# A change to a kernel

A Trainium2 kernel in raw Bass. Each change is traced through the code before it is run; then its result is given, and at the end why.

## The inputs

From the reference program:

~~~python
kernel_name = 'mk_flamingo_gated_d2_seqx_r8_421dc9'
~~~

The reference program's inputs, by name, type and shape:

~~~text
x: float32 [4, 256, 256]
ctx_1024: float32 [4, 256, 128]
mask_BxS2_bf1: bool [4, 256]
g_xattn: float32 [2]
g_ffn: float32 [2]
L0_xattn_in_proj_w: float32 [256, 128]
L0_xattn_conv_w: float32 [256, 1, 4]
L0_xattn_conv_b: float32 [256]
L0_xattn_x_proj_w: float32 [40, 256]
L0_xattn_dt_proj_w: float32 [256, 8]
L0_xattn_dt_proj_b: float32 [256]
L0_xattn_A_log: float32 [256, 16]
L0_xattn_D: float32 [256]
L0_ffn_gate_w: float32 [64, 256]
L0_ffn_wg: float32 [64, 256, 96]
L0_ffn_wu: float32 [64, 256, 96]
L0_ffn_wd: float32 [64, 96, 256]
L1_xattn_Wq: float32 [256, 2048]
L1_xattn_Wk: float32 [128, 1024]
L1_xattn_Wv: float32 [128, 1024]
L1_xattn_Wo: float32 [2048, 256]
L1_ffn_w1: float32 [1024, 256]
L1_ffn_b1: float32 [1024]
L1_ffn_ln_g: float32 [1024]
L1_ffn_ln_b: float32 [1024]
L1_ffn_w2: float32 [256, 1024]
L1_ffn_b2: float32 [256]
~~~

## The kernel

This version passes the check below. Parts that the changes do not touch are left out, as marked.

~~~python
from contextlib import ExitStack
import concourse.bass as bass
from concourse import mybir
ALU = mybir.AluOpType
ACT = mybir.ActivationFunctionType
AX = mybir.AxisListType
F32 = mybir.dt.float32
F32R = mybir.dt.float32r
BF16 = mybir.dt.bfloat16
I32 = mybir.dt.int32
U32 = mybir.dt.uint32
U8 = mybir.dt.uint8
P = 128
class Chain:
    def __init__(self, engine, sem):
        self.engine, self.sem, self.base, self.n = engine, sem, 0, 0
# ... lines 17 to 19 left out
    def wait(self, back=0):
# ... lines 21 to 24 left out
B, L, H, DM = 4, 256, 256, 128
NT = B * L // P
NS, NCONV, DTR = 16, 4, 8
DT = H // P
E, K, CAP, I = 64, 8, 64, 96
# ... lines 30 to 35 left out
GROUP = 4
RING = 4
NG = E // GROUP
# ... lines 39 to 41 left out
def build_program(nc, t, out):
    with ExitStack() as ctx:
# ... lines 44 to 48 left out
        ps = ctx.enter_context(nc.psum_tensor("ps", [P, 8, 512], F32))
# ... lines 50 to 55 left out
        through = sb("through", [P, P], BF16)
# ... lines 57 to 70 left out
        idx_x = sb("idx_x", [P, NG * 2], I32)
# ... lines 72 to 86 left out
        share = ebuf[:, 6 * H:8 * H].rearrange("p (c e) -> p c e", c=NT)
# ... lines 88 to 130 left out
        mqk, nvo, folded = [], [], []
        for pair, name in ((mqk, "mqk"), (nvo, "nvo")):
# ... lines 133 to 136 left out
        mqk = [m[:].rearrange("p n (a b) -> p n a b", a=2) for m in mqk]
        with ExitStack() as high_scope:
            eo_hi = sb("eo_hi", [P, 2, 2, H], F32R, high_scope)
        w1T = sb("w1T", [P, 2, FI], BF16)
        with ExitStack() as low_scope:
            eo_lo = sb("eo_lo", [P, 2, 2, H], F32R, low_scope)
# ... lines 143 to 148 left out
        results = [xn[:, 4:6, :], xn[:, 6:8, :], pexp[:].rearrange("p (q n) e -> p q (n e)", q=2)]
# ... lines 150 to 171 left out
        slot_tok = spent[:, 1536:1536 + NG * 2]
        slot_share = spent[:, 1568:1568 + 2 * RING].rearrange("p (s q) -> p s q", s=RING)
# ... lines 174 to 182 left out
        def gate_up_slot(g):
            if g == NG - 1:
# ... lines 185 to 192 left out
        G = sb("G", [P, 2, K, H])
# ... lines 194 to 201 left out
        qT = [sb(f"qT{k}", [P, 2, L], F32R) for k in range(2)]
# ... lines 203 to 220 left out
        xnT3 = [sb(f"xnT3_{k}", [P, 2, 2, L], F32R) for k in range(2)]
# ... lines 222 to 270 left out
        d_eo = [sem(f"d_eo{k}") for k in range(3)]
# ... lines 272 to 274 left out
        wabs_ready, summed, wtern_ready = sem("wabs_ready"), sem("summed"), sem("wtern_ready")
        wternT_in_psum, wternT_ready, mask_ready = sem("wternT_in_psum"), sem("wternT_ready"), sem("mask_ready")
        xeT_in_psum, xeT_ready, gu_done = sem("xeT_in_psum"), sem("xeT_ready"), sem("gu_done")
        sg_ready, hg_ready, turned_h = sem("sg_ready"), sem("hg_ready"), sem("turned_h")
        hT_ready, down_done, eo_ready = sem("hT_ready"), sem("down_done"), sem("eo_ready")
        d_gath = [[sem(f"d_gath{cc}{half}") for half in range(2)] for cc in range(2)]
        eo_hi_ready, eo_lo_ready = sem("eo_hi_ready"), sem("eo_lo_ready")
        combined, ve3_ready, rstd3_ready = sem("combined"), sem("ve3_ready"), sem("rstd3_ready")
        xn3_ready, xnT3_in_psum, xnT3_hi, xnT3_ready = (sem("xn3_ready"), sem("xnT3_in_psum"), sem("xnT3_hi"),
                                                        sem("xnT3_ready"))
        c_hi, c_ready, rows_ready = sem("c_hi"), sem("c_ready"), sem("rows_ready")
        q_done, q_hi, q_ready = sem("q_done"), sem("q_hi"), sem("q_ready")
        s_done, s_masked, p_exp, p_inv, p_ready = (sem("s_done"), sem("s_masked"), sem("p_exp"), sem("p_inv"),
                                                   sem("p_ready"))
        pT_in_psum, pT_ready = sem("pT_in_psum"), sem("pT_ready")
        av_done, o_hi, o_ready, o_added = sem("av_done"), sem("o_hi"), sem("o_ready"), sem("o_added")
        x3_ready = sem("x3_ready")
        f_var = [sem("f_var0"), sem("f_var1")]
        f_root = [sem("f_root0"), sem("f_root1")]
        f_q, f_qT_in_psum, f_qT, f_h_done = sem("f_q"), sem("f_qT_in_psum"), sem("f_qT"), sem("f_h_done")
        f_h, f_silu, f_hn, f_scaled = sem("f_h"), sem("f_silu"), sem("f_hn"), sem("f_scaled")
        f_act = sem("f_act")
        f_hq, f_hqT_in_psum, f_hqT, f_y, f_out = (sem("f_hq"), sem("f_hqT_in_psum"), sem("f_hqT"), sem("f_y"),
                                                  sem("f_out"))
        f_mean = sem("f_mean")
        f_front, f_back = sem("f_front"), sem("f_back")
        f_gated, f_rest, f_last = sem("f_gated"), sem("f_rest"), sem("f_last")
        comb_steps, ln_steps = sem("comb_steps"), sem("ln_steps")
        def feeds(slot):
            return [(f, slot - NH * (f + 1)) for f in range(B - 1) if 0 <= slot - NH * (f + 1) <= 27]
        block = ctx.enter_context(nc.Block())
        def wait_count(engine, s, n):
            if not isinstance(n, int) or n > 0:
# ... lines 308 to 313 stand in the diff
        def _(sp_):
            dma = sp_.dma_start
            dma(ctx_tm[:], t["ctx_1024"].rearrange("b (c p) d -> p (b c) d", p=P)).then_inc(d_ctx, 16)
            with nc.allow_non_contiguous_dma(reason="a few hundred values"):
                dma(win[:], t["L0_xattn_in_proj_w"].rearrange("(t p) d -> p t d", p=P)).then_inc(d_win, 16)
                dma(convw[:], t["L0_xattn_conv_w"].rearrange("(t p) a k -> p t (a k)", p=P)).then_inc(d_win, 16)
                dma(xpw[:], t["L0_xattn_x_proj_w"]).then_inc(d_small, 16)
                dma(dtw[:], t["L0_xattn_dt_proj_w"].rearrange("(t p) r -> p t r", p=P)).then_inc(d_small, 16)
                dma(gw_nat[:], t["L0_ffn_gate_w"]).then_inc(d_small, 16)
                dma(convb[:], t["L0_xattn_conv_b"].rearrange("(t p) -> p t", p=P)).then_inc(d_small, 16)
                dma(dtb[:], t["L0_xattn_dt_proj_b"].rearrange("(t p) -> p t", p=P)).then_inc(d_small, 16)
                dma(dskip[:], t["L0_xattn_D"].rearrange("(t p) -> p t", p=P)).then_inc(d_small, 16)
                dma(alog[:], t["L0_xattn_A_log"].rearrange("(t p) n -> p t n", p=P)).then_inc(d_small, 16)
                dma(gates[:, 0:2], t["g_xattn"].partition_broadcast(P)).then_inc(d_small, 16)
                dma(gates[:, 2:4], t["g_ffn"].partition_broadcast(P)).then_inc(d_small, 16)
            dma(x[:], t["x"].rearrange("b (c p) h -> p (b c) h", p=P)).then_inc(d_x, 16)
            dma(mk8[:].rearrange("p b l -> p (b l)"),
                t["mask"].rearrange("b l -> (b l)").partition_broadcast(P)).then_inc(d_mask, 16)
            sp_.wait_ge(zeros_ready, 1)
            dma(xrows[B * L:B * L + 1], zeros[:]).then_inc(d_zero, 16)
            dma(eout[SLOTS:SLOTS + 1], zeros[:, 0:H]).then_inc(d_zero, 16)
            def gate_up_load(g):
                slot = gate_up_slot(g)
                if g == RING:
                    sp_.wait_ge(wqT_in_psum, NKV)
                elif RING < g < NG - 1:
                    sp_.wait_ge(gu_done, g - RING + (g > 2 * RING))
# ... lines 341 to 344 left out
            def down_load(g):
                slot = g % RING if g < NG - 1 else RING
                if RING <= g < NG - 1:
                    sp_.wait_ge(down_done, g - RING + 1)
                dma(down_weights(slot)[0:I], t["L0_ffn_wd"][g * GROUP:g * GROUP + GROUP].rearrange("e i h -> i e h"))\
                    .then_inc(d_w[slot] if g < RING else down_landed[slot][0] if slot < RING else d_ffn, 16)
            for g in range(RING):
                gate_up_load(g)
                down_load(g)
            sp_.wait_ge(d_zero, 32)
            sp_.wait_ge(dt_ready, 2)
            sp_.wait_ge(dtlow_ready, 3)
            sp_.wait_ge(mask_ready, 1)
            dma(wk, t["L1_xattn_Wk"]).then_inc(d_kv, 16)
            dma(wvv, t["L1_xattn_Wv"]).then_inc(d_kv, 16)
            for j in range(2):
                dma(wq[:, :, j, :], t["L1_xattn_Wq"][P * j:P * j + P, :].rearrange("p (g n) -> p g n", g=NKV))\
                    .then_inc(d_qo, 16)
            dma(wo[:], t["L1_xattn_Wo"].rearrange("(h p) n -> p h n", p=P)).then_inc(d_qo, 16)
            gate_up_load(NG - 1)
            down_load(NG - 1)
            for hb in range(2):
                sp_.wait_ge(xn_ready, 4 * hb + 4)
                dma(xrows[512 * hb:512 * hb + 512, 0:H].rearrange("(c p) h -> p c h", p=P),
                    xn[:, 4 * hb:4 * hb + 4, :]).then_inc(d_rows, 16)
                sp_.wait_ge(chosen_ready, 2 * hb + 2)
                dma(xrows[512 * hb:512 * hb + 512, H:].rearrange("(c p) e -> p c e", p=P),
                    share[:, 4 * hb:4 * hb + 4, :]).then_inc(d_rows, 16)
            sp_.wait_ge(mn_done, NKV)
            sp_.wait_ge(d_ffn, 48)
# ... lines 375 to 381 stand in the diff
            for g in range(NG + 2):
                if g < RING:
                    gate_up_load(g + RING + 1)
                elif RING < g < NG - 1 - RING:
                    gate_up_load(g + RING)
                if 0 <= g - 2 < NG - 1 - RING:
                    down_load(g - 2 + RING)
                if g > 1:
                    put(g - 2)
            sp_.wait_ge(down_done, NG)
            sp_.wait_ge(combined, 2)
            for dst, name in ((b1v, "L1_ffn_b1"), (lng, "L1_ffn_ln_g"), (lnb, "L1_ffn_ln_b"), (b2v, "L1_ffn_b2")):
                dma(dst, t[name].partition_broadcast(P)).then_inc(d_kv, 16)
            out_rows = out.rearrange("b (c p) h -> b p c h", p=P)
            for b in range(B):
                if b + 1 < B:
                    sp_.wait_ge(f_out, b + 1)
                    dma(out_rows[b], yb).then_inc(d_out, 16)
            for k in range(2):
                sp_.wait_ge(f_out, B + k)
                dma(out_rows[B - 1][:, k], yb[:, k]).then_inc(d_out, 16)
            sp_.wait_ge(d_out, 16 * B + 16)
            for k in range(3):
                sp_.wait_ge(d_eo[k], 16 * ((NG + 2 - k) // 3))
            sp_.wait_ge(d_zero, 32)
        @block.gpsimd
        def _(pool):
# ... lines 409 to 444 left out
            def normal_rows(c):
                pool.wait_ge(rstd_ready, 2)
                nc.gpsimd.tensor_scalar(xn[:, c, :], x[:, c, :], mv[:, c, 0:1], rstd[:, c:c + 1],
                                        ALU.subtract, ALU.mult).then_inc(xn_ready, 1)
# ... lines 449 to 476 left out
            def take_rows(g):
                if g >= RING:
                    pool.wait_ge(hg_ready, g - RING + 1)
# ... lines 480 to 490 left out
            for g in range(RING, NG):
                take_rows(g)
            def gather(b, cc, k):
                if cc == 0 and k == 0:
# ... lines 495 to 497 left out
                col = K * (2 * b + cc) + k
                nc.gpsimd.indirect_dma_start(
                    G[:, cc, k, :], None, eout,
                    bass.IndirectOffsetOnAxis(ap=idx_g[:, col:col + 1], axis=0),
                    bounds_check=SLOTS, oob_is_err=False).then_inc(d_gath[cc][2 * k // K], 16)
# ... lines 503 to 536 left out
            for k in range(3):
                pool.wait_ge(d_eo[k], 16 * ((NG + 2 - k) // 3))
# ... lines 539 to 585 left out
        def _(act):
# ... lines 587 to 589 left out
            for k in range(2):
                act.wait_ge(ctxT_in_psum, k + 1)
                A(ctxT[:, 2 * k:2 * k + 2, PAD:], bank(k).rearrange("p (b l) -> p b l", b=2), ACT.Copy)\
                    .then_inc(ctxT_ready, 1)
            act.wait_ge(winT_in_psum, 1)
            A(winT[:, 1, 0, :], bank(4)[:, 0:P], ACT.Copy).then_inc(winT_ready, 1)
            act.wait_ge(winT_in_psum, 2)
            A(winT[:, 0], bank(5).rearrange("p (k e) -> p k e", k=NCONV), ACT.Copy).then_inc(winT_ready, 1)
            act.wait_ge(d_small, 144)
            def gate_rows(hb):
                for c in range(4 * hb, 4 * hb + 4):
                    A(sz[:, c, :], x[:, c, :], ACT.Silu, scale=rstd[:, c:c + 1], bias=nmr[:, c:c + 1])
# ... lines 602 to 612 left out
            for rows in (slice(64, 128), slice(0, 32)):
                A(split[rows, :], xdbl[rows, :], ACT.Copy).then_inc(split_high, 1)
            A(tg[:], gates[:], ACT.Tanh).then_inc(tg_ready, 1)
            A(amat[:], alog[:], ACT.Exp).then_inc(tg_ready, 1)
            for d in range(DT):
# ... lines 618 to 620 left out
                A(sp[2 * d + 1][:], sp[2 * d][:], ACT.Exp, scale=-1.0).then_inc(sp_exp, 1)
# ... lines 622 to 627 left out
            def decay(hb, m, j):
# ... lines 629 to 632 left out
                A(bank(d).rearrange("p (b l) -> p b l", b=2)[:, :, 1:],
                  dtv[:, d, 512 * hb:512 * hb + 512].rearrange("p (b l) -> p b l", b=2)[:, :, 1:],
                  ACT.Exp, scale=amat[:, d, bass.ds(2 * m + j // 2, 1)]).then_inc(da_ready, 1)
            def copy_b(hb, m, k):
                act.wait_ge(b_spread, 16 * hb + 2 * m + k + 1)
                wait_count(act, pool_dbu, 32 * hb + 2 * (2 * m + k) - 2)
                A(brow[:, k, :], bank(4), ACT.Copy).then_inc(b_copied, 1)
# ... lines 640 to 644 left out
            def rows_turned(hb, k):
                act.wait_ge(xnT_in_psum, 2 * hb + k + 1)
                A(dtv[:, k, 512 * hb:512 * hb + 512], bank(6 + k if hb else 5), ACT.Copy).then_inc(xnT_ready, 1)
# ... lines 648 to 650 left out
            def take_folded(n):
                g, k = n % NKV, 1 - n // NKV
                act.wait_ge(mn_done, n + 1)
                A((mqk, nvo)[k][0][:, 2 * g:2 * g + 2].rearrange("p a b c -> p (a b c)" if k == 0 else "p a b -> p (a b)"),
                  bank((n + 2) % 4), ACT.Copy)
                A(folded[k][:, 2 * g:2 * g + 2].rearrange("p a b -> p (a b)"), bank((n + 2) % 4), ACT.Copy)\
# ... lines 657 to 674 left out
            for n, k in enumerate((2, 3, 0, 1)):
                act.wait_ge(kvT_in_psum, n + 1)
                dst = (wkT, wvT)[k // 2]
                A(dst[:, 4 * (k % 2):4 * (k % 2) + 4, :].rearrange("p a b -> p (a b)"), bank(k), ACT.Copy)\
# ... lines 679 to 687 left out
            def turned_wq(g):
# ... lines 689 to 691 left out
                A(wqT[:, g % 2].rearrange("p a b -> p (a b)"), bank(6 + g % 2), ACT.Copy).then_inc(wqT_ready, 1)
            turned_wq(0)
            for g in range(NKV):
                if g + 1 < NKV:
                    turned_wq(g + 1)
                if g == 1:
                    act.wait_ge(idx_in_psum, 1)
                    act.wait_ge(cum_read, 2)
                    A(pos, counts, ACT.Copy).then_inc(pos_ready, 1)
                if g == 5:
                    act.wait_ge(idx_in_psum, 2)
                take_folded(NKV + g)
            def turn(g):
                act.wait_ge(xeT_in_psum, g + 1)
                wait_count(act, gu_done, g - 1)
                A(xeT[:, g % 2].rearrange("p q k c -> p (q k c)"), bank(g % 2), ACT.Copy).then_inc(xeT_ready, 1)
            def gate(g):
                act.wait_ge(gu_done, g + 1)
                wait_count(act, hg_ready, g - 1)
                A(sg[:, g % 2], bank(2 + g % 2)[:, 0:4 * I].rearrange("p (q i) -> p q i", q=2)[:, :, 0:I], ACT.Silu)\
                    .then_inc(sg_ready, 1)
            def turned_rows(g):
                act.wait_ge(turned_h, g + 1)
                wait_count(act, down_done, g - 1)
                A(hT[:, g % 2, :], ps[0:I, 6, 0:2 * P], ACT.Copy).then_inc(hT_ready, 1)
            def take_out(g):
                act.wait_ge(down_done, g + 1)
                act.wait_ge(hg_ready, g + 1)
                wait_count(act, d_eo[g % 3], 16 * (g // 3))
                wait_count(act, eo_lo_ready, g - 1)
                for q in range(2):
                    last = A(results[g % 3][:, q, :], ps[:, 4 + g % 2, H * q:H * q + H], ACT.Copy,
                             scale=slot_share[:, g % RING, q:q + 1])
                last.then_inc(eo_ready, 1)
# ... lines 726 to 731 stand in the diff
            for g in range(NG):
                if g + 2 < NG:
                    turn(g + 2)
                if g + 1 < NG:
                    gate(g + 1)
# ... lines 737 to 743 stand in the diff
                dst = w1T[:, k, :] if k < 2 else w2T[:, 4 * k - 8:4 * k - 4, :].rearrange("p a b -> p (a b)")
                A(dst, bank((k + 1) % 4).bitcast(BF16), ACT.Copy).then_inc(wternT_ready, 1)
            def context_high(b):
                wait_count(act, s_done, NH * (b - 1))
                A(cT[0][:, b % 2], ctxT[:, b, PAD:], ACT.Copy).then_inc(c_hi, 1)
            def context_rows(b):
# ... lines 750 to 762 stand in the diff
                wait_count(act, p_ready, i - 1)
                for tt in range(2):
                    last = A(pr[:, h % 2, tt, :], sneg[:, h % 2, tt, :], ACT.Exp, scale=-1.0,
                             bias=smin[:, h % 2, tt:tt + 1], accum_out=psum_[:, h % 2, tt:tt + 1])
                last.then_inc(p_exp, 1)
            def turned_p(b, h):
                i = NH * b + h
                act.wait_ge(pT_in_psum, i + 1)
                wait_count(act, av_done, i - 1)
                A(pT[:, h % 2].rearrange("p a b -> p (a b)"), bank(4), ACT.Copy).then_inc(pT_ready, 1)
            def o_high(b, h):
                i = NH * b + h
                act.wait_ge(av_done, i + 1)
                wait_count(act, o_added, i - 1)
                A(oT[0][:, h % 2], bank(3 + 2 * (h % 2))[:, 0:L], ACT.Copy).then_inc(o_hi, 1)
            def preload(at, function):
                A(spare_act[:, at:at + 1], mhalf[:, 0:1], function)
            def turned(f):
                act.wait_ge(f_qT_in_psum, f + 1)
                A(xqT, bank(2).bitcast(BF16)[:, 0:2 * H], ACT.Copy).then_inc(f_qT, 1)
            def silu(f, k):
                act.wait_ge(f_h, 2 * f + k + 1)
                wait_count(act, f_act, 6 * f)
                A(tanhs[k], hbuf[:, k, :], ACT.Tanh, scale=0.5).then_inc(f_silu, 1)
            def gelu(f, k):
                act.wait_ge(f_gated, 2 * f + k + 1)
                A(hbuf[:, k, :], hbuf[:, k, :], ACT.Gelu, scale=0.5, accum_out=fsum[:, k:k + 1]).then_inc(f_act, 1)
# ... lines 790 to 798 left out
            def turned_hidden(f, k):
                act.wait_ge(f_hqT_in_psum, 2 * f + k + 1)
                A(hqT[:, FI * k:FI * k + FI], bank(7 - 5 * k).bitcast(BF16), ACT.Copy).then_inc(f_hqT, 1)
            def tail_turned(k):
                act.wait_ge(f_qT_in_psum, B + k)
                A(xqT[:, H * k:H * k + H], bank(k).bitcast(BF16)[:, 0:H], ACT.Copy).then_inc(f_qT, 1)
            def tail_tanh(k, n):
                act.wait_ge(f_h, 2 * B - 2 + 2 * k + n + 1)
                act.wait_ge(f_act, 6 * B - 6)
                A(tanhs[k][:, 512 * n:512 * n + 512], hbuf[:, k, 512 * n:512 * n + 512], ACT.Tanh, scale=0.5)\
                    .then_inc(f_silu, 1)
            def tail_gelu(k, n):
                act.wait_ge(f_gated, 2 * B - 2 + 2 * k + n + 1)
                part = hbuf[:, k, 512 * n:512 * n + 512]
                A(part, part, ACT.Gelu, scale=0.5, accum_out=fhalf[:, k, n:n + 1]).then_inc(f_act, 1)
            def tail_deviation(k):
                act.wait_ge(f_mean, B + k)
                act.wait_ge(f_act, 6 * B - 6 + 3 * k + 2)
                A(squared, hbuf[:, k, :], ACT.Square, bias=fmean[:, k:k + 1], accum_out=fdev[:, k:k + 1])\
                    .then_inc(f_act, 1)
            def tail_squares(k):
                act.wait_ge(f_hn, 2 * B - 2 + k + 1)
                act.wait_ge(f_act, 6 * B + k)
                A(squared, hbuf[:, k, :], ACT.Square, accum_out=fsq[:, k:k + 1]).then_inc(f_act, 1)
            def tail_rounded(n):
                act.wait_ge(f_scaled, 2 * B - 2 + n + 1)
                A(hq[:, 512 * n:512 * n + 512], hbuf[:, 0, 512 * n:512 * n + 512], ACT.Copy, bias=-MAGIC)\
                    .then_inc(f_hq, 1)
            def tail_turned_hidden(n):
                act.wait_ge(f_hqT_in_psum, 2 * B - 2 + n + 1)
# ... lines 829 to 837 stand in the diff
                if 3 <= slot < NH * B + 3:
                    turned_p((slot - 3) // NH, (slot - 3) % NH)
                if b + 1 < B:
                    if h == 13:
                        context_high(b + 1)
                for f, at in feeds(slot):
                    if at == 9 and f < B - 2:
                        turned(f)
                    if at == (12 if f < B - 2 else 10):
                        silu(f, 1)
                    if at == 12 and f == B - 2:
                        gelu(f, 0)
                        gelu(f, 1)
                    if at == 18 and f < B - 2:
                        squares(f, 1)
                    if at == 22 and f < B - 2:
                        turned_hidden(f, 0)
                    if at == (22 if f < B - 2 else 20):
                        turned_hidden(f, 1)
                if 4 <= slot < NH * B + 4:
                    o_high((slot - 4) // NH, (slot - 4) % NH)
                if slot + 2 < NH * B:
                    q_high((slot + 2) // NH, (slot + 2) % NH)
                for f, at in feeds(slot):
                    if at == 8 and f == B - 2:
# ... lines 863 to 875 left out
                if b + 1 < B:
                    if h == 13:
                        norm_high(b + 1)
                    if h == 14:
                        context_rows(b + 1)
# ... lines 881 to 911 left out
        def _(pe):
# ... lines 913 to 1139 left out
            def gate_up(g):
# ... lines 1141 to 1146 left out
                wait_count(pe, hg_ready, g - 1)
# ... lines 1148 to 1150 left out
                            last = pe.matmul(ps[CAP * e:CAP * e + CAP, 2 + g % 2, 2 * I * q:2 * I * q + 2 * I]
                                             .rearrange("p (w i) -> p w i", w=2),
                                             xeT[:, g % 2, q, k, CAP * e:CAP * e + CAP],
                                             gate_up_weights(slot)[:, :, 2 * q + e, I * k:I * k + I],
                                             start=(k == 0), stop=(k == 1))
                last.then_inc(gu_done, 1)
            def turn_h(g):
                pe.wait_ge(hg_ready, g + 1)
                wait_count(pe, hT_ready, g)
                for q in range(2):
                    last = pe.transpose(ps[0:I, 6, P * q:P * q + P], hg[:, g % 2, q, :], ident[:])
                last.then_inc(turned_h, 1)
            def down(g):
                slot = g % RING if g < NG - 1 else RING
                if RING <= g < NG - 1:
                    pe.wait_ge(down_landed[slot][0], down_landed[slot][1] + 16 * (g // RING))
                pe.wait_ge(hT_ready, g + 1)
                wait_count(pe, eo_ready, g - 1)
                for q in range(2):
                    for e in range(2):
                        last = pe.matmul(ps[CAP * e:CAP * e + CAP, 4 + g % 2, H * q:H * q + H],
                                         hT[:, g % 2, P * q + CAP * e:P * q + CAP * e + CAP],
                                         down_weights(slot)[0:I, 2 * q + e, :], start=True, stop=True)
                last.then_inc(down_done, 1)
            pe.wait_ge(mn_copied, 2 * NKV)
# ... lines 1176 to 1181 stand in the diff
                                             (eo_hi, eo_lo)[n][:, g % 2, q, :], start=(g + q + tt + n == 0),
                                             stop=(g == NG - 1 and q + tt + n == 3))
                last.then_inc(summed, 1)
            def turn_ternary(k):
                if k % 2 == 0:
                    pe.wait_ge(wtern_ready, k // 2 + 1)
                src = wtern[k // 2]
                for j in range(8):
                    if k < 2:
                        part, at = src[:, H * j + P * k:H * j + P * k + P], P * j
                    else:
                        part = src[:, FI * (j % 2) + P * (4 * (k - 2) + j // 2):][:, 0:P]
                        at = H * (j // 2) + P * (j % 2)
                    last = pe.transpose(bank((k + 1) % 4).bitcast(BF16)[:, at:at + P], part, identb[:])
                last.then_inc(wternT_in_psum, 1)
            pe.wait_ge(idx_x_ready, 2)
            turn_rows(0)
            gate_up(0)
            for g in range(NG + 3):
                if g + 1 < NG:
                    turn_rows(g + 1)
                if 0 < g < NG:
                    gate_up(g)
                if g == 0:
                    pe.wait_ge(wabs_ready, 1)
                    pe.matmul(ps[:, 7, 0:2], ones[:], wabs[:], start=True, stop=True).then_inc(summed, 1)
                if 1 <= g < NG + 1:
# ... lines 1209 to 1220 stand in the diff
                return pe.matmul(o, lhs[1], rhs[0], start=False, stop=stop)
# ... lines 1222 to 1244 stand in the diff
                i = NH * b + h
                pe.wait_ge(q_ready, i + 1)
                if h == 0:
                    pe.wait_ge(c_ready, b + 1)
                wait_count(pe, s_masked, i)
                for tt in range(2):
                    last = mm3(ps[:, 1, L * tt:L * tt + L],
                               [q[:, h % 2, P * tt:P * tt + P] for q in qT], [v[:, b % 2] for v in cT], True, True)
                last.then_inc(s_done, 1)
            def turn_p(b, h):
                i = NH * b + h
                pe.wait_ge(p_ready, i + 1)
                wait_count(pe, pT_ready, i)
                for st in range(2):
                    for tt in range(2):
                        last = pe.transpose(ps[:, 4, L * st + P * tt:L * st + P * tt + P],
                                            pn[:, h % 2, tt, P * st:P * st + P], ident[:])
                last.then_inc(pT_in_psum, 1)
            def values(b, h):
                i = NH * b + h
                pe.wait_ge(pT_ready, i + 1)
                if h == 0:
                    pe.wait_ge(rows_ready, b + 1)
                wait_count(pe, o_ready, i - 1)
                for st in range(2):
# ... lines 1270 to 1272 left out
            def project(b, h):
# ... lines 1274 to 1277 left out
                for tt in range(2):
                    last = mm3(ps[:, 6, H * tt:H * tt + H], [v[:, h % 2, P * tt:P * tt + P] for v in oT],
# ... lines 1280 to 1315 left out
            def tail_turn_in(k):
                pe.wait_ge(f_q, B + k)
                pe.wait_ge((q_ready, s_masked)[k], NH * B)
# ... lines 1319 to 1399 left out
        def _(dve):
# ... lines 1401 to 1410 left out
            def taps(hb, between):
                dve.wait_ge(conv_done, hb + 1)
                found = bank(2 + hb).rearrange("p (b l) -> p b l", b=2)
                total = du[:, 1, 512 * hb:512 * hb + 512].rearrange("p (b l) -> p b l", b=2)
                chain.link(V.tensor_scalar(total, found, convw[:, 1, PAD:PAD + 1], None, ALU.mult))
                between()
                for k in range(PAD - 1, 0, -1):
                    back = PAD - k
                    chain.link(V.scalar_tensor_tensor(total[:, :, back:], found[:, :, 0:L - back], convw[:, 1, k:k + 1],
                                                      total[:, :, back:], ALU.mult, ALU.add))
                V.scalar_tensor_tensor(total[:, :, PAD:], found[:, :, 0:L - PAD], convw[:, 1, 0:1],
# ... lines 1422 to 1457 left out
            chain.link(V.tensor_tensor(rest[64:128, :], xdbl[64:128, :], split[64:128, :], ALU.subtract))
            chain.link(V.tensor_copy(split[64:128, :], rest[64:128, :]))
            chain.link(V.tensor_tensor(rest[96:128, :], rest[96:128, :], split[96:128, :], ALU.subtract))
# ... lines 1461 to 1466 left out
            for d in range(DT):
                dve.wait_ge(sp_u, d + 1)
                chain.step(V.scalar_tensor_tensor(sp[2 * d + 1][:], sp[2 * d][:], -1.0, sp[2 * d + 1][:],
                                                  ALU.add, ALU.subtract))
            chain.wait()
            for d in range(DT):
                dve.wait_ge(sp_ln, d + 1)
                chain.link(V.tensor_tensor(dtv[:, d], dtv[:, d], sp[2 * d + 1][:], ALU.subtract))
# ... lines 1475 to 1524 left out
            def lower_logits(hb):
# ... lines 1526 to 1528 left out
                V.tensor_tensor(lsub[:], logits, nmax[:].unsqueeze(2).to_broadcast([P, 4, E]), ALU.subtract)\
# ... lines 1530 to 1540 left out
            def shares(hb):
# ... lines 1542 to 1544 left out
                V.tensor_tensor(share[:, half, :], pexp[:, half, :], wtop[:].unsqueeze(2).to_broadcast([P, 4, E]),
                                ALU.mult).then_inc(chosen_ready, 1)
            def cum_out(hb):
# ... lines 1548 to 1551 left out
                chain.link(V.tensor_scalar(eights, whole, 3.5, 8 * MAGIC, ALU.subtract, ALU.add))
                V.tensor_scalar(counts[:, half, :], whole, CAP + 2.0, None, ALU.min)
                V.scalar_tensor_tensor(below[:, half, :], eights, 8 * MAGIC, whole, ALU.subtract, ALU.subtract)\
# ... lines 1555 to 1565 left out
            def picks_of_slots():
# ... lines 1567 to 1573 left out
                chain.step(V.tensor_tensor(last_pick.rearrange("p (e b) -> p e b", e=2),
                                           each[:, :, 7:8].to_broadcast([P, 2, 8]), each, ALU.subtract))
# ... lines 1576 to 1633 left out
            for c in range(4, NT):
                V.tensor_scalar(xn[:, c, :], x[:, c, :], mv[:, c, 0:1], rstd[:, c:c + 1],
                                ALU.subtract, ALU.mult).then_inc(xn_ready, 1)
# ... lines 1637 to 1673 left out
            def weight_scales():
                dve.wait_ge(summed, 1)
                chain.link(V.tensor_scalar(wmean[:], ps[:, 7, 0:2], 1.0 / (H * FI), 1e-5, ALU.mult, ALU.max))
                chain.link(V.reciprocal(wscale[:], wmean[:]))
            def ternary(k, step):
# ... lines 1679 to 1682 left out
                if step == 1:
                    chain.step(V.tensor_scalar(flat, flat, MAGIC, 1.0, ALU.subtract, ALU.min))
                if step == 2:
                    V.tensor_scalar(wtern[k], flat, -1.0, None, ALU.max).then_inc(wtern_ready, 1)
            def folded_low(k):
                dve.wait_ge(mn_copied, 2 * NKV)
                span = slice(NH // 2 * (k % 2), NH // 2 * (k % 2) + NH // 2)
                high, low = (d[:, span].rearrange("p a b c -> p (a b c)" if k < 2 else "p a b -> p (a b)")
                             for d in (mqk, nvo)[k // 2])
                full = folded[k // 2][:, span].rearrange("p a b -> p (a b)")
                V.tensor_tensor(low, full, high.bitcast(F32), ALU.subtract).then_inc(mn_low, 1)
            def gated(g):
                dve.wait_ge(sg_ready, g + 1)
                wait_count(dve, turned_h, g - 1)
                up = bank(2 + g % 2)[:, 0:4 * I].rearrange("p (q i) -> p q i", q=2)[:, :, I:2 * I]
                V.tensor_tensor(hg[:, g % 2], sg[:, g % 2], up, ALU.mult).then_inc(hg_ready, 1)
            def slot_shares(g):
                dve.wait_ge(d_xe[g % RING], 32 * (g // RING + 1))
                for e in range(2):
                    rows = slice(CAP * e, CAP * e + CAP)
                    at = 2 * ROW * (g % RING) + H + GROUP * g + e
                    chain.step(V.tensor_copy(slot_share[rows, g % RING, :], xe_flat[rows, at:at + ROW + 3:ROW + 2]))
            def placed(g):
                wait_count(dve, summed, g)
                dve.wait_ge(idx_x_ready, 2)
                for q in range(2):
# ... lines 1709 to 1714 stand in the diff
                    .then_inc(eo_lo_ready, 1)
            weight_sums()
            dve.wait_ge(d_rows, 64)
            dve.wait_ge(consts_ready, 6)
            for g in range(2):
                slot_shares(g)
                gated(g)
            for g in range(NG):
                if g + 2 < NG:
                    slot_shares(g + 2)
                if g > 0:
                    low_out(g - 1)
                if g + 2 < NG:
                    gated(g + 2)
                if g == 0:
                    weight_scales()
                    choice_ids()
                if g == 1:
                    choice_slots()
                if 2 <= g < NT:
                    slots_of(g)
                if g == NT:
                    choice_indices()
                if 7 < g < 11:
                    for n in (2 * g - 16, 2 * g - 15):
                        ternary(n // 3, n % 3)
                if 2 < g < 5:
                    folded_low(g - 3)
# ... lines 1743 to 1749 stand in the diff
                at = 8 * (b - 1) + 4 * cc
                wide, into, plus = ((2, 0, 4), (2, 2, 6), (2, 0, 2), (1, 0, 1))[k]
                for half in range(2):
                    if k < 2:
                        dve.wait_ge(d_gath[cc][half], 8 * K * b)
                if k > 1:
                    dve.wait_ge(comb_steps, at + k)
                V.tensor_tensor(G[:, cc, into:into + wide, :], G[:, cc, into:into + wide, :],
                                G[:, cc, plus:plus + wide, :], ALU.add).then_inc(comb_steps, 1)
            def add_experts(b, cc):
                c = 2 * b + cc
                if b == 0:
                    dve.wait_ge(summed, NG + 1)
                    found = ps[:, 7, H * cc:H * cc + H]
                else:
                    dve.wait_ge(comb_steps, 8 * (b - 1) + 4 * cc + 4)
                    found = G[:, cc, 0, :]
                V.scalar_tensor_tensor(x[:, c, :], found, tg[:, 2:3], x[:, c, :], ALU.mult, ALU.add)\
                    .then_inc(combined, 1)
                dve.wait_ge(combined, c + 1)
                V.bn_stats(stats[:, cc, :], x[:, c, :]).then_inc(ln_steps, 1)
                dve.wait_ge(ln_steps, 2 * c + 1)
                hold(1)
                V.bn_aggr(mv[:, cc, :], stats[:, cc, :]).then_inc(ln_steps, 1)
                if cc == 1:
                    dve.wait_ge(ln_steps, 4 * b + 4)
                    V.tensor_scalar(ve3[:], mv[:, 0:2, 1], EPS, None, ALU.add)\
                        .then_inc(ve3_ready, 1)
            def norm3(b):
                dve.wait_ge(rstd3_ready, b + 1)
# ... lines 1780 to 1786 stand in the diff
                last.then_inc(xn3_ready, 1)
            def low(dst, src, hi, s):
                V.tensor_tensor(dst, src, hi.bitcast(F32), ALU.subtract).then_inc(s, 1)
            def context_low(b):
# ... lines 1791 to 1797 stand in the diff
            def q_low(b, h):
# ... lines 1799 to 1805 stand in the diff
                wait_count(dve, p_exp, i - 1)
                hold(0)
                for tt in range(2):
                    last = V.tensor_tensor_reduce(sneg[:, h % 2, tt, :], ps[:, 1, L * tt:L * tt + L], mbias[:, b, :],
                                                  -(DH ** -0.5), 3e38, ALU.add, ALU.min,
                                                  accum_out=smin[:, h % 2, tt:tt + 1])
                last.then_inc(s_masked, 1)
            def inverse(b, h):
                i = NH * b + h
                dve.wait_ge(p_exp, i + 1)
                wait_count(dve, p_ready, i - 1)
                V.reciprocal(pinv[:, h % 2, :], psum_[:, h % 2, :]).then_inc(p_inv, 1)
            def o_low(b, h):
                i = NH * b + h
                dve.wait_ge(o_hi, i + 1)
                wait_count(dve, o_added, i - 1)
                low(oT[1][:, h % 2], bank(3 + 2 * (h % 2))[:, 0:L], oT[0][:, h % 2], o_ready)
            def add_attention(b):
                dve.wait_ge(o_added, NH * b + NH)
                pair = x[:, 2 * b:2 * b + 2, :].rearrange("p a h -> p (a h)")
                V.scalar_tensor_tensor(pair, bank(6), tg[:, 1:2], pair, ALU.mult, ALU.add).then_inc(x3_ready, 1)
            def tail_add(k):
                dve.wait_ge(o_added, NH * B)
                row = x[:, 2 * B - 2 + k, :]
                V.scalar_tensor_tensor(row, ps[:, 6, H * k:H * k + H], tg[:, 1:2], row, ALU.mult, ALU.add)\
# ... lines 1831 to 1869 left out
            def front_norm(f):
                step, sync = steps_of(f_front, 13, f, 4)
                for k in range(2):
                    step(V.tensor_scalar(xf[:, k, :], x[:, 2 * f + k, :], mv[:, 2 + k, 0:1], None, ALU.subtract))
                sync()
                step(V.tensor_reduce(famax[:, 0, :], xf, AX.X, ALU.max, apply_absolute_value=True))
            def front_round(f):
# ... lines 1877 to 1884 left out
                V.tensor_scalar(xq, xf.rearrange("p a h -> p (a h)"), MAGIC, None, ALU.subtract).then_inc(f_q, 1)
# ... lines 1886 to 1925 left out
            def scale_round(f, k):
# ... lines 1927 to 1930 left out
                V.tensor_scalar(hq[:, FI * k:FI * k + FI], hbuf[:, k, :], MAGIC, None, ALU.subtract)\
# ... lines 1932 to 1969 left out
            def tail_norm(k):
                step, sync = tail_steps(0)
                step(V.tensor_scalar(xf[:, k, :], x[:, 2 * B - 2 + k, :], mv[:, 2 + k, 0:1], None, ALU.subtract))
# ... lines 1973 to 1975 left out
            def tail_round(k):
# ... lines 1977 to 1983 left out
                V.tensor_scalar(xq[:, H * k:H * k + H], xf[:, k, :], MAGIC, None, ALU.subtract).then_inc(f_q, 1)
# ... lines 1985 to 2036 left out
            def tail_whole(n):
                dve.wait_ge(f_scaled, 2 * B + n + 1)
                V.tensor_scalar(hq[:, FI + 512 * n:FI + 512 * n + 512], hbuf[:, 1, 512 * n:512 * n + 512], MAGIC, None,
                                ALU.subtract).then_inc(f_last, 1)
# ... lines 2041 to 2056 left out
            for cc in range(2):
                add_experts(0, cc)
# ... lines 2059 to 2207 left out
def kernel(**inputs):
# ... lines 2209 to 2223 left out
    return r.results[0]["out_0"]
~~~

## The check

Each version is built for the chip and then run in the instruction-level simulator with its race detector on. The run must end, and the outputs must be finite and agree with the reference within bounds. A version can fail by a data race, a semaphore race, a deadlock, NaN or inf, wrong values, a read of memory that it has not written, or a refusal by the build. The simulator fills memory that was never written with NaN and refuses most reads of bytes that still belong to an earlier tile. The race detector takes semaphore waits and drains, with what follows from them, as order. Queue order serves between TensorE's matmuls and transposes, except in the row-tile case below; on another engine it does not order a compute instruction's write after an earlier compute instruction's read, whatever the distance. It also counts as data races, when nothing orders them, two engines on one PSUM bank and 32-partition quadrant, reads included; two matmuls from different row tiles of one tiling mode into one bank and quadrant; and two Pool instructions in which different Q7 cores both read or both write the same 16 partitions, the cores being counted from each operand's start partition. A wait on an engine's compute instruction covers its earlier compute instructions. Most reads of SBUF or PSUM bytes last written under another tensor's name are refused, padding included.

## Change 1, to the kernel above

~~~diff
--- before.py
+++ after.py
@@ -308,6 +308,8 @@
                 engine.wait_ge(s, n)
         def bank(k):
             return ps[:, k, :]
+        def query_out(i):
+            return ps[:, 5 if i == 1 else 0, 0:L]
         def cols(ap, a, b):
             return ap[:, a:b]
         @block.sync
@@ -375,7 +377,7 @@
             dma(w1, t["L1_ffn_w1"].rearrange("(c p) h -> p c h", p=P)).then_inc(d_ffn, 16)
             dma(w2, t["L1_ffn_w2"].rearrange("(c p) n -> p c n", p=P)).then_inc(d_ffn, 16)
             def put(g):
-                sp_.wait_ge(eo_ready, g + 1)
+                sp_.wait_ge(eo_ready, g + 1 if g < NG - 1 else NG + 1)
                 dma(eout[2 * P * g:2 * P * g + 2 * P].rearrange("(q p) h -> p q h", p=P), results[g % 3])\
                     .then_inc(d_eo[g % 3], 16)
             gate_up_load(RING)
@@ -726,6 +728,17 @@
                 act.wait_ge(eo_ready, g + 1)
                 wait_count(act, summed, g)
                 A(eo_hi[:, g % 2], results[g % 3], ACT.Copy).then_inc(eo_hi_ready, 1)
+            def take_out_last():
+                g = NG - 1
+                act.wait_ge(down_done, NG)
+                act.wait_ge(hg_ready, NG)
+                act.wait_ge(d_eo[g % 3], 16 * (g // 3))
+                act.wait_ge(eo_lo_ready, g - 1)
+                act.wait_ge(summed, g)
+                for q in range(2):
+                    found, share = ps[:, 4 + g % 2, H * q:H * q + H], slot_share[:, g % RING, q:q + 1]
+                    A(results[g % 3][:, q, :], found, ACT.Copy, scale=share).then_inc(eo_ready, 1)
+                    A(eo_hi[:, g % 2, q, :], found, ACT.Copy, scale=share).then_inc(eo_hi_ready, 1)
             turn(0)
             turn(1)
             gate(0)
@@ -737,7 +750,7 @@
                 turned_rows(g)
                 if g > 0:
                     take_out(g - 1)
-            take_out(NG - 1)
+            take_out_last()
             for k in (0, 2, 1, 3):
                 act.wait_ge(summed, NG + k % 2)
                 act.wait_ge(wternT_in_psum, k + 1)
@@ -750,13 +763,18 @@
                 wait_count(act, av_done, NH * (b - 1))
                 A(cS[:, b % 2], ctx_tm[:, 2 * b:2 * b + 2, :], ACT.Copy, scale=alive[:, b:b + 1]).then_inc(rows_ready, 1)
             def norm_high(b):
-                act.wait_ge(xnT3_in_psum, b + 1)
+                if b == 0:
+                    for j in range(2):
+                        act.wait_ge(xnT3_in_psum, j + 1)
+                        A(xnT3[0][:, 0, j, :], ps[:, 2, L * j:L * j + L], ACT.Copy).then_inc(xnT3_hi, 1)
+                    return
+                act.wait_ge(xnT3_in_psum, b + 2)
                 A(xnT3[0][:, b % 2].rearrange("p a b -> p (a b)"), bank(2), ACT.Copy).then_inc(xnT3_hi, 1)
             def q_high(b, h):
                 i = NH * b + h
                 act.wait_ge(q_done, i + 1)
                 wait_count(act, s_done, i - 1)
-                A(qT[0][:, h % 2], bank(0)[:, 0:L], ACT.Copy).then_inc(q_hi, 1)
+                A(qT[0][:, h % 2], query_out(i), ACT.Copy).then_inc(q_hi, 1)
             def exps(b, h):
                 i = NH * b + h
                 act.wait_ge(s_masked, i + 1)
@@ -829,9 +847,9 @@
                 A(hqT[:, 512 * n:512 * n + 512], bank(5 - 3 * n).bitcast(BF16)[:, 0:512], ACT.Copy).then_inc(f_hqT, 1)
             preload(0, ACT.Exp)
             context_high(0)
-            context_rows(0)
             norm_high(0)
             q_high(0, 0)
+            context_rows(0)
             q_high(0, 1)
             for slot in range(NH * B + 5):
                 b, h = divmod(slot, NH)
@@ -1176,6 +1194,8 @@
             def combine(g):
                 pe.wait_ge(eo_lo_ready, g + 1)
                 for q in range(2):
+                    if g == NG - 1 and q == 1:
+                        pe.wait_ge(eo_lo_ready, NG + 1)
                     for tt in range(2):
                         for n in range(2):
                             last = pe.matmul(ps[:, 7, H * tt:H * tt + H], place[:, g % 2, q, P * tt:P * tt + P],
@@ -1209,12 +1229,13 @@
                     turn_h(g - 1)
                 if g > NG:
                     turn_ternary(g - NG - 1)
+                if g == NG + 2:
+                    turn_ternary(2)
                 if 1 < g < NG + 2:
                     down(g - 2)
                 if g > 2:
                     combine(g - 3)
-            for k in range(2, 4):
-                turn_ternary(k)
+            turn_ternary(3)
             def mm3(o, lhs, rhs, start, stop):
                 pe.matmul(o, lhs[0], rhs[0], start=start, stop=False)
                 pe.matmul(o, lhs[0], rhs[1], start=False, stop=False)
@@ -1222,23 +1243,27 @@
             def turn_xn3(b):
                 pe.wait_ge(xn3_ready, b + 1)
                 if b == 0:
-                    pe.wait_ge(wternT_ready, 4)
+                    pe.wait_ge(wternT_ready, 3)
                 elif b > 1:
                     pe.wait_ge(f_h, 2 * (b - 1))
                 for j in range(2):
                     for cc in range(2):
                         last = pe.transpose(ps[:, 2, L * j + P * cc:L * j + P * cc + P],
                                             xn[:, cc, P * j:P * j + P], ident[:])
-                last.then_inc(xnT3_in_psum, 1)
+                    if b == 0 or j == 1:
+                        last.then_inc(xnT3_in_psum, 1)
             def queries(b, h):
                 i = NH * b + h
-                if h == 0:
-                    pe.wait_ge(xnT3_ready, b + 1)
+                if h == 0 and b > 0:
+                    pe.wait_ge(xnT3_ready, b + 2)
                 if b == 0 and h == 0:
                     pe.wait_ge(mn_low, 4)
-                wait_count(pe, q_ready, i)
+                    pe.wait_ge(wternT_ready, 4)
+                wait_count(pe, q_ready, (0, 0, 1)[i] if i < 3 else i)
                 for j in range(2):
-                    last = mm3(ps[:, 0, 0:L], [m[:, h, j, :] for m in mqk],
+                    if i == 0:
+                        pe.wait_ge(xnT3_ready, j + 1)
+                    last = mm3(query_out(i), [m[:, h, j, :] for m in mqk],
                                [v[:, b % 2, j, :] for v in xnT3], j == 0, j == 1)
                 last.then_inc(q_done, 1)
             def scores(b, h):
@@ -1709,6 +1734,12 @@
                     col = 2 * g + q
                     chain.step(V.tensor_scalar(place[:, g % 2, q, :], iota_tok, slot_tok[:, col:col + 1], None,
                                                ALU.is_equal))
+            def low_out_last(q):
+                g = NG - 1
+                dve.wait_ge(eo_ready, NG + q)
+                dve.wait_ge(eo_hi_ready, NG + q)
+                V.tensor_tensor(eo_lo[:, g % 2, q, :], results[g % 3][:, q, :], eo_hi[:, g % 2, q, :].bitcast(F32),
+                                ALU.subtract).then_inc(eo_lo_ready, 1)
             def low_out(g):
                 dve.wait_ge(eo_hi_ready, g + 1)
                 V.tensor_tensor(eo_lo[:, g % 2], results[g % 3], eo_hi[:, g % 2].bitcast(F32), ALU.subtract)\
@@ -1743,7 +1774,8 @@
                 if 10 < g < 13:
                     folded_low(g - 9)
                 placed(g)
-            low_out(NG - 1)
+            for q in range(2):
+                low_out_last(q)
             def hold(at):
                 V.memset(spare[:, at:at + 1], 0.0)
             def add_choices(b, cc, k):
@@ -1780,7 +1812,7 @@
                 if b == 0:
                     dve.wait_ge(d_rows, 64)
                 else:
-                    dve.wait_ge(xnT3_in_psum, b)
+                    dve.wait_ge(xnT3_in_psum, b + 1)
                 for cc in range(2):
                     last = V.tensor_scalar(xn[:, cc, :], x[:, 2 * b + cc, :], mv[:, cc, 0:1], rstd3[:, cc:cc + 1],
                                            ALU.subtract, ALU.mult)
@@ -1791,7 +1823,12 @@
                 dve.wait_ge(c_hi, b + 1)
                 low(cT[1][:, b % 2], ctxT[:, b, PAD:], cT[0][:, b % 2], c_ready)
             def norm_low(b):
-                dve.wait_ge(xnT3_hi, b + 1)
+                if b == 0:
+                    for j in range(2):
+                        dve.wait_ge(xnT3_hi, j + 1)
+                        low(xnT3[1][:, 0, j, :], ps[:, 2, L * j:L * j + L], xnT3[0][:, 0, j, :], xnT3_ready)
+                    return
+                dve.wait_ge(xnT3_hi, b + 2)
                 low(xnT3[1][:, b % 2].rearrange("p a b -> p (a b)"), bank(2),
                     xnT3[0][:, b % 2].rearrange("p a b -> p (a b)"),
                     xnT3_ready)
@@ -1799,7 +1836,7 @@
                 i = NH * b + h
                 dve.wait_ge(q_hi, i + 1)
                 wait_count(dve, s_done, i - 1)
-                low(qT[1][:, h % 2], bank(0)[:, 0:L], qT[0][:, h % 2], q_ready)
+                low(qT[1][:, h % 2], query_out(i), qT[0][:, h % 2], q_ready)
             def masked(b, h):
                 i = NH * b + h
                 dve.wait_ge(s_done, i + 1)
~~~

### Trace

1. The diff, hunk by hunk.
 - `query_out(i)`: bank 5 columns 0:256 for i = 1, otherwise bank 0.
 - `put`: the last group waits `eo_ready` NG + 1.
 - `take_out_last` replaces `take_out(NG - 1)`: bank 5, `results[0]`, `eo_hi[:, 1, q]`, two increments each of `eo_ready` and `eo_hi_ready`.
 - `norm_high`: b = 0 split in halves of bank 2, `xnT3_in_psum` 1 and 2, `xnT3_hi` twice; later b wait b + 2. `q_high` reads `query_out(i)`.
 - Scalar prologue: `context_rows(0)` moved after `q_high(0, 0)`.
 - `combine`: an extra wait on `eo_lo_ready` before q = 1 of the last group.
 - `turn_ternary(2)` moved into the loop at g = NG + 2.
 - `turn_xn3`: b = 0 waits `wternT_ready` 3 and increments per half. `queries`: new waits, bank by `query_out`.
 - `low_out_last(q)`: two halves of `eo_lo[:, 1]`. `norm3` waits b + 1; `norm_low` is split for b = 0; `q_low` reads `query_out(i)`.

2. Counts of the last expert group. NG = 64 / 4 = 16, so g = 15. `take_out` for 0..14 leaves `eo_ready` and `eo_hi_ready` at 15; the halves take both to 16 and 17. `put(15)` waits 17, after both halves of `results[0]`. `low_out_last(q)` waits 16 + q on both. `eo_lo_ready` goes 15, 16, 17, and `combine(15)` waits 16, then 17. The counts agree.

3. May `take_out_last` overwrite its targets? `results[0]` was last used by group 12: its DMA is the fifth on `d_eo[0]`, and `16 * (15 // 3)` = 80 covers it. `low_out(12)` is the thirteenth `eo_lo_ready`, and the wait is 14; it also covers the Scalar read of `results[0]`, because `low_out(12)` waited for `eo_hi_ready` 13. `eo_hi[:, 1]` was read by `combine(13)`, the fifteenth `summed` counting the `wabs` matmul; `act.wait_ge(summed, g)` is 15. Does that wait block the way to `down(15)`? `combine(13)` is in PE trip 16 and needs only `low_out(13)`, so no cycle. The local name `share` hides the outer one only inside this function.

4. `turn_ternary(2)` writes bank (2 + 1) % 4 = 3 in trip 18. The last gate/up output there is group 15, read by Scalar `gate(15)` and Vector `gated(15)`. `turn_h(15)` in trip 16 waited for `hg_ready` 16, and `gated` follows `sg_ready`, so bank 3 is free. It waits `wtern_ready` 2; ternary steps n = 0..5 run at g = 8, 9, 10 on Vector, ahead of anything depending on this transpose. No deadlock.

5. `wternT_ready` lowered to 3 before `turn_xn3(0)`. Scalar copies in the order k = 0, 2, 1, 3, from banks 1, 3, 2, 0. The third copy drains bank 2, the bank that `turn_xn3` writes. Bank 0 is drained by the fourth, and `queries(0, 0)` waits `wternT_ready` 4 before its first matmul. `w1T` is allocated once `eo_hi`'s scope has closed; the k = 1 copy still waits `summed` 17, after both halves of `combine(15)`. Closed.

6. Bank 5 for query 1. Its previous readers are the four Scalar copies of `take_out_last`. They precede the `wternT` copies on the same engine, and PE has waited for `wternT_ready` 4, which covers them. The next writer is `values(0, 1)` in bank 3 + 2 = 5; it waits `pT_ready` 2, which follows the scores of query 1, which wait `q_ready` 2. For i = 2, `(0, 0, 1)[2]` = 1 waits until `q_low(0, 0)` has drained bank 0. For i = 3 the wait is 3, covering query 2. Closed.

7. Counts of the xn transposes. `turn_xn3(0)` gives 2 and each later b gives 1, so block b ends at b + 2. `norm_high(b)` waits b + 2; `norm3(b)` needs block b - 1 finished, b + 1; `norm_low` and `queries` for b > 0 wait b + 2. For query 0, half j waits `xnT3_ready` j + 1, the half just written. Any further wait on these semaphores in omitted lines cannot be judged.

8. Is bank 2 shared safely during the split of b = 0? PE runs, with no wait between the two halves:
 `last = pe.transpose(ps[:, 2, L * j + P * cc:L * j + P * cc + P], ...)`
 `if b == 0 or j == 1: last.then_inc(xnT3_in_psum, 1)`
 With j = 0 it writes columns 0:256 and increments to 1. It goes straight on to j = 1, columns 256:512 of the same 2 KiB bank, on all 128 partitions.
 Scalar runs `act.wait_ge(xnT3_in_psum, 1)` and then `A(xnT3[0][:, 0, 0, :], ps[:, 2, 0:256], ACT.Copy)`. Count 1 is reached before the j = 1 transposes are done, and PE waits on nothing from Scalar before them. The Scalar read and the two j = 1 PE writes are therefore unordered, in one bank and all four quadrants. The columns are disjoint, but PSUM in the Trainium skill says that a different address in the same bank and quadrant still collides, and the check counts this pair as a data race.

9. Is there an indirect order? The next PE wait after the j = 1 transposes is in code that follows them, so it cannot delay them. `wternT_ready` 3 and `xn3_ready` 1 were met before j = 0. Nothing on Scalar between count 1 and the copy requires count 2. The race stands.

10. The Vector side has the same fault. `norm_low(0)` waits `xnT3_hi` 1 and reads `ps[:, 2, 0:256]`. Scalar's second copy waits only `xnT3_in_psum` 2 and reads `ps[:, 2, 256:512]`; it does not wait for `xnT3_ready` 1. Two readers on different engines are in one bank and quadrant without order. Vector's j = 0 read is also unordered with the j = 1 PE writes, since `xnT3_hi` 1 implies only `xnT3_in_psum` 1. Before the change one increment came after all four transposes, Scalar read the bank once, and Vector waited for that copy.

11. `context_rows(0)` later on Scalar: `rows_ready` is awaited at `values(0, 0)`, after the scores of query 0, and `q_high(0, 0)` needs nothing from `cS`. No cycle is visible.

12. Weighing. The new counts, the reuse of bank 5, the last-group split and the ternary move all close. The split of bank 2 for b = 0 leaves PE writes against a Scalar read, then Scalar against Vector reads, without any wait. That lack of order is in the program on every schedule. The values could still be correct, since the columns are disjoint, so the failure expected is the race detector's report of a PSUM bank conflict in `turn_xn3(0)` / `norm_high(0)`.

Verdict before the run: it fails with a data race (chance of passing: 4 in 100).

### Result

The version failed with a data race.

~~~text
PsumBankConflict: PSUM bank conflict (core 0): Activation READ(ps) and the earlier PE WRITE(ps) both use PSUM bank 2, partitions 0-31, and nothing orders them: the earlier instruction is PE instruction #827 and engine Activation is only synchronized with PE instructions through #825.
Prior Instruction I-3706 :  PE Matmult out=[dt.float32@ps_set+1408:[[4096, 128], [1, 128]]] in=[dt.float32@ident_set:[[128, 128], [1, 128]], dt.float32@xn_set+384:[[2048, 128], [1, 128]]] start_tensor_calc=True stop_tensor_calc=True is_transpose=True tile_size=(128, 128) tile_position=(0, 0)  update:S[xnT3_in_psum]++1
Current Instruction I-1549 : ACT Activation wait:S[xnT3_in_psum]>=1 out=[dt.float32r@xnT3_0_set:[[1024, 128], [1, 256]]] in=[dt.float32@ps_set+1024:[[4096, 128], [1, 256]], 0, 1, 0] func=ActivationFunctionType.Copy  update:S[xnT3_hi]++1
~~~

## Trying a fix

Step 8 holds: PE #827 is the last j = 1 transpose, and Activation's wait at 1 reaches only #825. Step 10's Vector read shares the cure. The halves need separate banks; waits would undo the overlap. Bank 1 is drained by `wternT_ready` 1 and next written by `scores(0, 0)`.

~~~diff
--- before.py
+++ after.py
@@ -311,4 +311,6 @@
         def query_out(i):
             return ps[:, 5 if i == 1 else 0, 0:L]
+        def norm_out(b, j):
+            return ps[:, 1 if b == 0 and j == 1 else 2, L * j:L * j + L]
         def cols(ap, a, b):
             return ap[:, a:b]
@@ -767,5 +769,5 @@
                     for j in range(2):
                         act.wait_ge(xnT3_in_psum, j + 1)
-                        A(xnT3[0][:, 0, j, :], ps[:, 2, L * j:L * j + L], ACT.Copy).then_inc(xnT3_hi, 1)
+                        A(xnT3[0][:, 0, j, :], norm_out(0, j), ACT.Copy).then_inc(xnT3_hi, 1)
                     return
                 act.wait_ge(xnT3_in_psum, b + 2)
@@ -1249,5 +1251,5 @@
                 for j in range(2):
                     for cc in range(2):
-                        last = pe.transpose(ps[:, 2, L * j + P * cc:L * j + P * cc + P],
+                        last = pe.transpose(norm_out(b, j)[:, P * cc:P * cc + P],
                                             xn[:, cc, P * j:P * j + P], ident[:])
                     if b == 0 or j == 1:
@@ -1827,5 +1829,5 @@
                     for j in range(2):
                         dve.wait_ge(xnT3_hi, j + 1)
-                        low(xnT3[1][:, 0, j, :], ps[:, 2, L * j:L * j + L], xnT3[0][:, 0, j, :], xnT3_ready)
+                        low(xnT3[1][:, 0, j, :], norm_out(0, j), xnT3[0][:, 0, j, :], xnT3_ready)
                     return
                 dve.wait_ge(xnT3_hi, b + 2)
~~~

Each half now has its own bank, written by PE, then read by Scalar, then by Vector, each step behind a wait. `scores(0, 0)` waits `q_ready` 1, which follows `xnT3_ready` 2 and so both reads of bank 1. No count or space changes. The risk is a left-out PE line that writes bank 1 in between, or a second fault hidden by the first; both look unlikely. Chance of passing: 87 in 100.

The patched version passed the check.

The run confirms that the j = 1 half in bank 1 removes the reported conflict and that no second fault shows; the patched version was not run on a chip. The patch cures the fault, adds no wait and keeps both halves of the split. The same helper serves the Scalar and Vector reads. That `scores(0, 0)` is the next writer of bank 1 is likely from the printed lines, but some PE lines are left out.

## Why change 1 failed

The rule is the check's, and PSUM in the Trainium skill has it too: engines are kept apart per bank × quadrant, reads included, and disjoint columns still collide.

By the skill page a chip would be harmed if the accesses overlap: `PSUM_COLLISION`, status 1004, and mostly wrong data for colliding readers.

The trace in hindsight. The forecast before the first run was right, by the real cause: step 8 named the pair in the message, and step 9 ruled out an indirect order. One statement in step 12 gives a reason that does not hold on a chip: "The values could still be correct, since the columns are disjoint". The skill page measured collisions at disjoint columns too, with colliding readers mostly getting wrong data, so disjoint columns are no reason. These counts stand when recounted: 80 on `d_eo[0]`, `summed` 15 and 17, `xnT3_in_psum` b + 2. Step 10's Scalar and Vector reads of bank 2 are a second pair that the message does not name; the patched version separates them into banks 2 and 1. Step 6 took the bank that `values` writes from `o_high`, since that matmul's lines are left out. The pass supports steps 2 to 7 and 11 in the simulator only.

To carry over. When one PSUM increment is split into per-half increments so that a reader can start early, check that the halves lie in different banks (or quadrants), or that waits order the accesses, for the writer against each reader and for the two reading engines against each other; disjoint columns of one bank and quadrant are not enough.
